# A change to a kernel

A Trainium2 kernel in raw Bass. Each change is traced through the code before it is run; then its result is given, and at the end why.

## The kernel

This version passes the check below. Parts that the changes do not touch are left out, as marked.

~~~python
import math
from contextlib import ExitStack
import numpy as np
import concourse.bass as bass
from concourse import mybir
F32 = mybir.dt.float32
F16 = mybir.dt.float16
I32 = mybir.dt.int32
BF16 = mybir.dt.bfloat16
ALU = mybir.AluOpType
ACT = mybir.ActivationFunctionType
AXX = mybir.AxisListType.X
RMAX = bass.bass_isa.ReduceOp.max
P = 128
HALVES = 2
GOLAY_N, GOLAY_R = 24, 12
XS = 1024.0
CS = 16384.0
WS = 8192.0
EPS = 1e-5
INFO_W = 64
GT = 4
U = 4
FAR = 1 << 20
BLOCKS = (2, 4, 8, 16, 32)
def fourier_constants(E):
    H = E // 2
# ... lines 28 to 38 left out
    C = E // P
# ... lines 40 to 46 left out
def routing_constants(NE, cap, TB):
    pairs = [(a, b) for a in range(NE) for b in range(a + 1, NE)]
    first, second = np.asarray(pairs).T
    q = np.arange(len(pairs))
    ramp = NE - np.arange(NE)
    key = NE * (NE - first) + (NE - second)
    region = q * cap
    carry = np.tile(np.arange(TB) > 0, len(pairs))
    tile = np.arange(P)[:, None] + P * np.arange(2)[None, :]
    not_before = -(np.arange(P)[:, None] >= np.arange(P)[None, :]).astype(np.float64)
    same = np.concatenate([ramp, key, first, second, region, region // P, carry])
    return np.concatenate([np.broadcast_to(same, (P, same.size)), tile, not_before], axis=1)
def build(nc, x_in, W_el, b_el, W_le, b_le, router_w, experts, consts, out):
    B, S, E = x_in.shape
    NE = experts.shape[0]
    N = B * S
    T = N // P
    C = E // P
    H = E // 2
    CH = H // P
    NG = T // GT
    TB = U * GT
    R = T // TB
    NL = NE + GOLAY_N
    LH = 4
    NQ = NE * (NE - 1) // 2
    NT = -(-(T + NQ - 1) // U) * U
    TROWS = NQ * T + 2 * P
# ... lines 75 to 77 left out
    info_dram = nc.dram_tensor("token_info", (N, INFO_W), F32, kind="Internal").ap()
    info_tiles = info_dram.rearrange("(t p) w -> p t w", p=P)
    pair_tokens = nc.dram_tensor("pair_tokens", (TROWS, P), I32, kind="Internal").ap()
    pair_slots = pair_tokens.rearrange("r (c o) -> (r c) o", o=1)
    ctx = ExitStack()
    with ctx:
        def sb(name, shape, dt=F32):
            return ctx.enter_context(nc.sbuf_tensor(name, shape, dt))
        def sem(name):
            return ctx.enter_context(nc.semaphore(name))
# ... lines 88 to 92 left out
        CW = NE + 5 * NQ + NQ * TB + 2 + P
# ... lines 94 to 136 left out
        tile_tok = sb("tile_tok", [P, 2 * P], I32)
        tile_exp = sb("tile_exp", [1, 2, 2 * P], I32)
        gidx = sb("gidx", [P, U], I32)
        sidx = sb("sidx", [P, U], I32)
        small = sb("small", [P, 256])
        psum = ctx.enter_context(nc.psum_tensor("banks", [P, 8, 512], F32))
# ... lines 143 to 178 left out
        def two(t, i):
            return t[:, i:i + 2 * E].rearrange("p (s e) -> p s e", s=2)
        def two16(t, i):
            return t[:, i:i + E].bitcast(F16).rearrange("p (s e) -> p s e", s=2)
        x2 = xb[:, 0:U * E].rearrange("p (s e) -> p s e", s=U)
        raw2, uv2, o2, ysb2, s2, sg2 = (two(xb, U * E + 2 * E * i) for i in range(6))
        t2, z2, g2 = (two(arena, 2 * E * i) for i in range(3))
        hi2, lo2 = (two16(arena, 6 * E + E * i) for i in range(2))
        hl2 = arena[:, 8 * E:10 * E].bitcast(F16).rearrange("p (s v c e) -> p s v c e", s=2, v=2, c=C)
        bT2 = arena[0:96, 10 * E:10 * E + P].bitcast(BF16).rearrange("p (s e) -> p s e", s=2)
        inf2 = arena[:, 11 * E:11 * E + U * INFO_W].rearrange("p (s w) -> p s w", s=U)
        v, at = {}, 0
        for name, m in (("st", 12), ("mv", 4), ("ve", 2), ("sd", 2), ("r0", 2), ("rt", 2), ("mu", 5), ("cnt", 5), ("ly", 5),
                        ("D", 1), ("wD", 1), ("a", 1), ("b", 1), ("arg", C), ("ph", C), ("s1", C), ("q1", C), ("q2", C)):
            v[name] = small[:, at:at + m]
            at += m
        v["st"] = v["st"].rearrange("p (r k) -> p r k", r=2)
        v["mv"] = v["mv"].rearrange("p (r k) -> p r k", r=2)
        def sems(names):
            return [sem(x) for x in names.split()]
        ld_x01, ld_cst, ld_small, ld_router = sems("ld_x01 ld_cst ld_small ld_router")
        ld_w = [sem(f"ld_w{i}") for i in range(LH)]
        ld_x = [sem(f"ld_x{i}") for i in range(U)]
        dch, pch, d_ready, act_setup, filt_ready = sems("vector_chain pool_chain d_ready act_setup filt_ready")
        ident_ready, ones_ready, info_init, zeroed, far_ready, far_stored = sems(
            "ident_ready ones_ready info_init zeroed far_ready far_stored")
        c_mm, c_copied, c_lo_ready, m_mm, wel_ready, m_copied, rt_mm, wcat_raw, wmean_mm, wcat_ready, wle_ready = sems(
            "c_mm c_copied c_lo_ready m_mm wel_ready m_copied rt_mm wcat_raw wmean_mm wcat_ready wle_ready")
        amax_ready, amax_red, wscale_ready, wpm_ready, whi_ready, wlo_ready = sems(
            "amax_ready amax_red wscale_ready wpm_ready whi_ready wlo_ready")
        sort_init, iota_ready = sems("sort_init iota_ready")
        t1_done, t1_copied, mm1_done, latT_copied, back_done, lat_copied = sems(
            "t1_done t1_copied mm1_done latT_copied back_done lat_copied")
        stats_ready, aggr_ready, var_ready, sd_ready, newton, rstd_ready = sems(
            "stats_ready aggr_ready var_ready sd_ready newton rstd_ready")
        route_a, route_c, route_d, dx_ready, exp_ready, corr_ready, bits_copied = sems(
            "route_a route_c route_d dx_ready exp_ready corr_ready bits_copied")
        pairs_ready, rank_mm, slot_ready, scattered, info_ready, info_stored = sems(
            "pairs_ready rank_mm slot_ready scattered info_ready info_stored")
        slot_seen, latT_seen = sems("slot_seen latT_seen")
        rows_ready, rows_loaded, rows_float, rows_turned, exps_mm, tiles_ready = sems(
            "rows_ready rows_loaded rows_float rows_turned exps_mm tiles_ready")
        ld_x2 = [sem(f"ld_x2_{i}") for i in range(U)]
        stored = [sem(f"stored{i}") for i in range(2)]
        inf_init, gidx_ready, sidx_ready, raw_ready, uv_ready, hi_ready, split_ready = sems(
            "inf_init gidx_ready sidx_ready raw_ready uv_ready hi_ready split_ready")
        uvT_done, hl_ready, e_done, t_ready, z_ready, g_ready, y_done, y_copied, s_ready, sg_ready, o_ready = sems(
            "uvT_done hl_ready e_done t_ready z_ready g_ready y_done y_copied s_ready sg_ready o_ready")
        block = ctx.enter_context(nc.Block())
        def after(eng, s, v):
            if isinstance(v, int) and v <= 0:
                return
            eng.wait_ge(s, v)
        def rounds(eng, count, step, head=1):
            for i in range(head):
                for k in range(U):
                    step(i, k)
            with eng.Fori(head, count - 1) as i:
                for k in range(U):
                    step(i, k)
            for k in range(U):
                step(count - 1, k, last=True)
        def at(i, k, ahead):
            return i + (k + ahead) // U, (k + ahead) % U
        def later_than_first(i):
            return not (isinstance(i, int) and i == 0)
        @block.sync
        def _(sp):
# ... lines 247 to 263 left out
            def load(i, k):
                after(sp, t1_done, GT * ((i - 1) * U + k + 1))
                after(sp, stats_ready, (i - 1) * U + k + 1)
                sp.dma_start(xbuf[:, k], x_tiles[:, bass.ds((i * U + k) * GT, GT), :]).then_inc(ld_x[k], 16)
            for k in range(U):
                load(0, k)
# ... lines 270 to 273 left out
        def _(pool):
            G = nc.gpsimd
            n = [0]
            def link(ins):
                n[0] += 1
                ins.then_inc(pch, 1)
                pool.wait_ge(pch, n[0])
            G.memset(wle, 0.0).then_inc(zeroed, 1)
# ... lines 282 to 293 left out
            G.memset(info_bits[:, :, :, GOLAY_N:GOLAY_N + 1], 1.0).then_inc(info_init, 1)
            for half in range(NE // LH):
                pool.wait_ge(amax_ready, LH * (half + 1))
                hs = slice(LH * half, LH * half + LH)
                G.partition_all_reduce(amax_all[:, hs], amax[:, hs], P, RMAX).then_inc(amax_red, 1)
                for e in range(LH * half, LH * half + LH):
                    after(pool, whi_ready, e - 1)
                    after(pool, wlo_ready, e - 1)
                    r, w = raw[:, e % LH], wpm[:, e % 2]
                    G.tensor_tensor(w[:, 0:CH], r[:, 0:CH], r[:, CH:C], ALU.add)
                    G.tensor_tensor(w[:, CH:C], r[:, 0:CH], r[:, CH:C], ALU.subtract).then_inc(wpm_ready, 1)
            def scatter(i):
                pool.wait_ge(slot_ready, i + 1)
                pool.sem_inc(slot_seen, 1)
                for t in range(TB):
                    pool.indirect_dma_start(
                        out=pair_slots, out_offset=bass.IndirectOffsetOnAxis(ap=slot[:, 0, t:t + 1], axis=0),
                        in_=tok[:, 1, t:t + 1], in_offset=None).then_inc(scattered, 16)
            pool.wait_ge(far_stored, 16)
            scatter(0)
# ... lines 314 to 316 left out
            pool.wait_ge(scattered, 16 * T)
            pool.wait_ge(rows_ready, 1)
            for h in range(2):
                pool.indirect_dma_start(out=tokT[:, h], out_offset=None, in_=pair_tokens,
                                        in_offset=bass.IndirectOffsetOnAxis(ap=trow[:, h:h + 1], axis=0)).then_inc(rows_loaded, 16)
            G.memset(arena[:, 11 * E:11 * E + U * INFO_W], 0.0).then_inc(inf_init, 1)
            pool.wait_ge(inf_init, 1)
            pool.wait_ge(info_stored, 16 * R)
            def gather(k):
                tokens = bass.IndirectOffsetOnAxis(ap=gidx[:, k:k + 1], axis=0)
                pool.indirect_dma_start(out=x2[:, k], out_offset=None, in_=x_rows, in_offset=tokens,
                                        bounds_check=N - 1, oob_is_err=False).then_inc(ld_x2[k], 16)
                pool.indirect_dma_start(out=inf2[:, k], out_offset=None, in_=info_dram, in_offset=tokens,
                                        bounds_check=N - 1, oob_is_err=False).then_inc(ld_x2[k], 16)
            def scatter_out(k):
                pool.indirect_dma_start(out=out_rows, out_offset=bass.IndirectOffsetOnAxis(ap=sidx[:, k:k + 1], axis=0),
                                        in_=o2[:, k % 2], in_offset=None,
                                        bounds_check=N - 1, oob_is_err=False).then_inc(stored[k % 2], 16)
            def halves(i, k):
                j, b = i * U + k, k % 2
                pool.wait_ge(ld_x2[k], 32 * (i + 1))
                after(pool, uv_ready, j - 1)
                G.tensor_tensor(raw2[:, b, 0:H], x2[:, k, 0:H], x2[:, k, H:E], ALU.add)
                G.tensor_tensor(raw2[:, b, H:E], x2[:, k, 0:H], x2[:, k, H:E], ALU.subtract).then_inc(raw_ready, 1)
            def step(i, k, last=False):
                j, b = i * U + k, k % 2
                first = not later_than_first(i) and k == 0
                if not first:
                    pool.wait_ge(o_ready, j)
                    pool.wait_ge(sidx_ready, j)
                if not (last and k + 3 >= U):
                    pool.wait_ge(gidx_ready, j + 4)
                if not (last and k + 2 >= U):
                    halves(*at(i, k, 2))
                if not first:
                    scatter_out((k - 1) % U)
                if not (last and k + 3 >= U):
                    gather((k + 3) % U)
                pool.wait_ge(y_copied, j + 1)
                after(pool, sg_ready, j - 1)
                G.tensor_tensor(s2[:, b, 0:H], ysb2[:, b, 0:H], ysb2[:, b, H:E], ALU.add)
                G.tensor_tensor(s2[:, b, H:E], ysb2[:, b, 0:H], ysb2[:, b, H:E], ALU.subtract).then_inc(s_ready, 1)
                pool.wait_ge(sg_ready, j + 1)
                after(pool, stored[b], 16 * (i * (U // 2) + k // 2))
                G.tensor_tensor(o2[:, b], sg2[:, b], x2[:, k], ALU.add).then_inc(o_ready, 1)
            for k in range(3):
                pool.wait_ge(gidx_ready, k + 1)
                gather(k)
            halves(0, 0)
            halves(0, 1)
            rounds(pool, NT // U, step)
            pool.wait_ge(o_ready, NT)
            pool.wait_ge(sidx_ready, NT)
            scatter_out(U - 1)
            for b in range(2):
                pool.wait_ge(stored[b], 16 * (NT // 2))
        @block.scalar
        def _(act):
            act.wait_ge(d_ready, 1)
            nc.scalar.activation(v["sd"], v["ve"], ACT.Sqrt).then_inc(act_setup, 1)
            act.wait_ge(d_ready, 2)
            nc.scalar.activation(v["ly"], v["cnt"], ACT.Ln).then_inc(act_setup, 1)
            act.wait_ge(d_ready, 3)
            nc.scalar.activation(v["s1"], v["arg"], ACT.Sin, scale=0.5)
            nc.scalar.activation(v["q1"], v["arg"], ACT.Sin, scale=0.25)
            nc.scalar.activation(v["q2"], v["ph"], ACT.Sin, scale=0.5).then_inc(act_setup, 1)
            for s in range(2):
                act.wait_ge(c_mm, s + 1)
                cps = psum[:, s].rearrange("p (k h) -> p k h", k=CH)
                nc.scalar.activation(cf[:, s], cps, ACT.Copy)
                nc.scalar.activation(c_hi[:, s], cps, ACT.Copy).then_inc(c_copied, 1)
            act.wait_ge(m_mm, 1)
            nc.scalar.activation(msb, psum[:, 2, 0:C * GOLAY_N].rearrange("p (c n) -> p c n", c=C), ACT.Copy,
                                 scale=1.0 / CS).then_inc(m_copied, 1)
            act.wait_ge(rt_mm, 1)
            nc.scalar.activation(wcat[:, :, 0:NE], psum[:, 3, 0:C * NE].rearrange("p (c n) -> p c n", c=C),
                                 ACT.Copy).then_inc(m_copied, 1)
            for e in range(NE):
                act.wait_ge(wscale_ready, e // LH + 1)
                act.wait_ge(wpm_ready, e + 1)
                nc.scalar.activation(w_hi[:, e], wpm[:, e % 2], ACT.Copy, scale=wscale[:, e:e + 1]).then_inc(whi_ready, 1)
            def turn_copy(i, k, q):
                t = (i * U + k) * GT + q
                act.wait_ge(t1_done, t + 1)
                if q == 0:
                    after(act, mm1_done, i * U + k - 1)
                nc.scalar.activation(xT4[:, k % 2, :, q * P:(q + 1) * P], psum[:, q % 2].rearrange("p (c n) -> p c n", c=C),
                                     ACT.Copy).then_inc(t1_copied, 1)
            def latT_copy(i, k):
                g = i * U + k
                act.wait_ge(mm1_done, g + 1)
                after(act, back_done, g - 1)
                nc.scalar.activation(latT[:, k % 2], psum[:, 2], ACT.Copy).then_inc(latT_copied, 1)
            def exps(n):
                act.wait_ge(dx_ready, n + 1)
                nc.scalar.activation(ex, dl, ACT.Exp)
                nc.scalar.activation(e2, d2, ACT.Exp).then_inc(exp_ready, 1)
            def bits_copy(n):
                act.wait_ge(corr_ready, n + 1)
                after(act, info_stored, 16 * n)
                for c in range(3):
                    last = nc.scalar.activation(info_bits[:, :, c, 0:GOLAY_N], bits.rearrange("p n t -> p t n"), ACT.Copy)
                last.then_inc(bits_copied, 1)
            def info_store(n):
                act.wait_ge(info_ready, n + 1)
                act.wait_ge(bits_copied, n + 1)
                act.dma_start(info_tiles[:, bass.ds(n * TB, TB), :], info[:, :, :]).then_inc(info_stored, 16)
            def step1(i, k, last=False):
                ahead = not (last and k + 1 >= U)
                if later_than_first(i) and k == 1:
                    exps(i - 1)
                if ahead:
                    turn_copy(*at(i, k, 1), 0)
                latT_copy(i, k)
                if later_than_first(i) and k == 1:
                    bits_copy(i - 1)
                if ahead:
                    for q in range(1, GT):
                        turn_copy(*at(i, k, 1), q)
                if k == 2:
                    act.wait_ge(var_ready, i + 1)
                    nc.scalar.activation(rt1[:, 1], rt1[:, 0], ACT.Sqrt).then_inc(sd_ready, 1)
                if later_than_first(i) and k == 3:
                    info_store(i - 1)
            act.wait_ge(far_stored, 16)
            act.wait_ge(info_init, 1)
            for q in range(GT):
                turn_copy(0, 0, q)
            rounds(act, R, step1, head=2)
            exps(R - 1)
            bits_copy(R - 1)
            info_store(R - 1)
            def front(i, k):
                j, b = i * U + k, k % 2
                act.wait_ge(uvT_done, j + 1)
                after(act, y_done, j - 1)
                nc.scalar.activation(hl2[:, b], psum[:, 0].bitcast(F16).rearrange("p (v c n) -> p v c n", v=2, c=C), ACT.Copy)
                nc.scalar.activation(bT2[:, b], psum[0:96, 1, 0:P // 2].bitcast(BF16), ACT.Copy).then_inc(hl_ready, 1)
            def step(i, k, last=False):
                j, b = i * U + k, k % 2
                if not (last and k + 1 >= U):
                    front(*at(i, k, 1))
                act.wait_ge(e_done, 2 * j + 1)
                after(act, z_ready, j - 1)
                nc.scalar.activation(t2[:, b], psum[:, 4 + b], ACT.Identity, scale=inf2[:, k, 3:4],
                                     bias=inf2[:, k, 2:3]).then_inc(t_ready, 1)
                act.wait_ge(z_ready, j + 1)
                after(act, sg_ready, j - 1)
                nc.scalar.activation(g2[:, b], z2[:, b], ACT.Silu).then_inc(g_ready, 1)
                act.wait_ge(y_done, j + 1)
                after(act, s_ready, j - 1)
                nc.scalar.activation(ysb2[:, b], psum[:, 2 + b], ACT.Copy, scale=1.0 / (XS * CS)).then_inc(y_copied, 1)
            front(0, 0)
            rounds(act, NT // U, step)
        @block.vector
        def _(dve):
            n = [0]
            def link(ins):
                n[0] += 1
                ins.then_inc(dch, 1)
                dve.wait_ge(dch, n[0])
            def chain(s, base):
                c = [0]
                def link_in(ins):
                    c[0] += 1
                    ins.then_inc(s, 1)
                    dve.wait_ge(s, base + c[0])
                return link_in
            V = nc.vector
            dve.wait_ge(ld_x01, 16)
# ... lines 487 to 491 left out
            link(last)
            V.tensor_scalar(v["ve"], v["mv"][:, :, 1], EPS, None, ALU.add).then_inc(d_ready, 1)
            dve.wait_ge(act_setup, 1)
            link(V.reciprocal(v["r0"], v["sd"]))
# ... lines 496 to 499 left out
            for r in range(2):
                last = V.tensor_scalar(junk[:, r * E:(r + 1) * E], x01[:, r * E:(r + 1) * E], v["mv"][:, r, 0:1],
                                       v["r0"][:, r:r + 1], ALU.subtract, ALU.mult)
            link(last)
            for c, side in enumerate(BLOCKS):
                last = V.tensor_reduce(v["mu"][:, c:c + 1], junk[:, 0:side * side], AXX, ALU.add)
            link(last)
            for c, side in enumerate(BLOCKS):
                last = V.tensor_scalar(v["mu"][:, c:c + 1], v["mu"][:, c:c + 1], 1.0 / (side * side), None, ALU.mult)
            link(last)
            for c, side in enumerate(BLOCKS):
                link(V.tensor_scalar(x01[:, 0:side * side], junk[:, 0:side * side], v["mu"][:, c:c + 1], 0.0, ALU.is_gt,
                                     ALU.add, accum_out=v["cnt"][:, c:c + 1]))
            V.tensor_scalar(v["cnt"], v["cnt"], 1.0, None, ALU.max).then_inc(d_ready, 1)
            dve.wait_ge(ld_cst, 16)
            dve.wait_ge(act_setup, 2)
# ... lines 516 to 519 left out
            V.tensor_scalar(v["a"], v["D"], 0.5, 1.0, ALU.mult, ALU.add)
            V.tensor_scalar(v["b"], v["D"], 0.1, None, ALU.mult)
            link(V.tensor_tensor(v["ph"], ka, ka, ALU.mult))
            link(V.tensor_tensor(v["wD"], v["wD"], v["D"], ALU.mult))
            V.tensor_scalar(v["arg"], ka, v["a"], v["wD"], ALU.mult, ALU.add)
            link(V.scalar_tensor_tensor(v["ph"], v["ph"], v["b"], ka, ALU.mult, ALU.subtract))
            V.tensor_scalar(v["ph"], v["ph"], v["wD"], None, ALU.add).then_inc(d_ready, 1)
            dve.wait_ge(act_setup, 3)
            V.tensor_tensor(v["q1"], v["q1"], v["q1"], ALU.mult)
# ... lines 529 to 534 left out
            for c in range(C):
                last = V.tensor_scalar(tabf[:, c], tab[:, c], v["q1"][:, c:c + 1], 2.0 * CS, ALU.mult, ALU.mult)
            last.then_inc(filt_ready, 1)
            dve.wait_ge(ld_small, 16 * 8)
            V.tensor_tensor(welpm[:, 0:CH], welraw[:, 0:CH], welraw[:, CH:C], ALU.add)
            V.tensor_tensor(welpm[:, CH:C], welraw[:, 0:CH], welraw[:, CH:C], ALU.subtract).then_inc(wel_ready, 1)
            V.tensor_scalar(bel[:, :], bel[:, :], -1.0, None, ALU.mult)
            V.tensor_tensor(wlpm[:, 0:H], wle[:, 0:H], wle[:, H:E], ALU.add)
# ... lines 543 to 548 left out
            V.tensor_copy(wle3[32:64], wlm[32:64])
            V.tensor_tensor(wle3[64:96], wlr[64:96], wlm[64:96], ALU.subtract).then_inc(wle_ready, 1)
            for s in range(2):
                dve.wait_ge(c_copied, s + 1)
                V.tensor_tensor(c_lo[:, s], psum[:, s].rearrange("p (k h) -> p k h", k=CH), c_hi[:, s],
                                ALU.subtract).then_inc(c_lo_ready, 1)
            V.tensor_copy(nbefore[:, :], nbefore_c)
            V.tensor_copy(used[:, :], region_c).then_inc(sort_init, 1)
# ... lines 557 to 560 left out
            V.tensor_tensor(wcat[:, 0:CH, NE:NL], msb[:, 0:CH], msb[:, CH:C], ALU.add)
            V.tensor_tensor(wcat[:, CH:C, NE:NL], msb[:, 0:CH], msb[:, CH:C], ALU.subtract).then_inc(wcat_raw, 1)
            dve.wait_ge(wmean_mm, 1)
            V.tensor_tensor(wcat[:, :, 0:NL], wcat[:, :, 0:NL], psum[:, 4, 0:NL].unsqueeze(1).broadcast_to([P, C, NL]),
                            ALU.subtract).then_inc(wcat_ready, 1)
            for half_no in range(NE // LH):
                for e in range(LH * half_no, LH * half_no + LH):
# ... lines 568 to 575 left out
                ins = V.tensor_scalar(wscale[:, hs], wscale[:, hs], WS, None, ALU.mult)
                ins.then_inc(wscale_ready, 1)
                dve.wait_ge(wscale_ready, half_no + 1)
                for e in range(LH * half_no, LH * half_no + LH):
                    dve.wait_ge(whi_ready, e + 1)
                    V.scalar_tensor_tensor(w_lo[:, e], wpm[:, e % 2], wscale[:, e:e + 1], w_hi[:, e], ALU.mult,
                                           ALU.subtract).then_inc(wlo_ready, 1)
            def stats(i, k):
                dve.wait_ge(ld_x[k], 16 * (i + 1))
                for q in range(GT):
                    last = V.bn_stats(st6[:, k * GT + q], xbuf[:, k, q])
                last.then_inc(stats_ready, 1)
            def deviations(i):
                dve.wait_ge(stats_ready, U * (i + 1))
                V.tensor_copy(rt1[:, 3], st6[:, :, 0])
                for t in range(TB):
                    last = V.bn_aggr(mv1[:, t], st6[:, t])
                last.then_inc(aggr_ready, 1)
                dve.wait_ge(aggr_ready, i + 1)
                V.tensor_scalar(rt1[:, 0], mv1[:, :, 1], EPS, None, ALU.add).then_inc(var_ready, 1)
                V.tensor_scalar(mean2[:, :], mv1[:, :, 0], 2.0, None, ALU.mult)
            def inverse_root(i):
                ve, sd, r0, rt = (rt1[:, c] for c in range(4))
                link_n = chain(newton, 4 * i)
                dve.wait_ge(sd_ready, i + 1)
                link_n(V.reciprocal(r0, sd))
                link_n(V.tensor_tensor(rt, r0, r0, ALU.mult))
                link_n(V.tensor_tensor(rt, rt, ve, ALU.mult))
                link_n(V.tensor_scalar(rt, rt, -0.5, 1.5, ALU.mult, ALU.add))
                V.tensor_tensor(rstd[:, :], r0, rt, ALU.mult).then_inc(rstd_ready, 1)
            def over(a):
                return a.rearrange("p n t -> p t n")
            def each(a, m):
                return a.unsqueeze(1).broadcast_to([P, m, TB])
            def along(a, m):
                return a.unsqueeze(2).broadcast_to([P, m, TB])
            def choose(n):
# ... lines 613 to 635 left out
                lk(V.tensor_reduce(m2, over(l2), AXX, ALU.max))
                V.tensor_tensor(d2, m2, m1, ALU.subtract).then_inc(dx_ready, 1)
                lk(V.tensor_tensor(eq, l2, each(m2, NE), ALU.is_equal))
                lk(V.tensor_tensor(sc, eq, along(ramp, NE), ALU.mult))
# ... lines 640 to 677 left out
            def place(n):
# ... lines 679 to 681 left out
                dve.wait_ge(rank_mm, n + 1)
                V.tensor_scalar(tokf[:, :], tokf[:, :], float(P * TB), None, ALU.add)
                lk(V.tensor_tensor(totals[:, :, 0], totals[:, :, 0], used[:, :], ALU.add))
                lk(V.tensor_tensor_scan(ranks.rearrange("p q t -> p (q t)"), carry_c, psum[:, 7, 0:NQ * TB], 0.0,
# ... lines 686 to 689 left out
                lk(V.tensor_reduce(slotf, over(slots), AXX, ALU.add))
                after(dve, scattered, 16 * TB * n)
                V.tensor_copy(tok[:, 1, :], tokf[:, :])
                V.tensor_copy(slot[:, 0, :], slotf).then_inc(slot_ready, 1)
            def step1(i, k, last=False):
                later = later_than_first(i)
                if not (last and k + 1 >= U):
                    stats(*at(i, k, 1))
                if later and k == 0:
                    choose(i - 1)
                if later and k == 2:
                    weigh(i - 1)
                if k == 2:
                    deviations(i)
                if later and k == 3:
                    place(i - 1)
                if k == 3:
# ... lines 707 to 717 left out
            V.memset(tcmp[:, :, NQ:NQ + 1], 0.0)
            link(V.tensor_tensor(count, used[:, :], region_c, ALU.subtract))
            link(V.tensor_scalar(tiles, count, 1.0 / P, (P - 1) / (2.0 * P), ALU.mult, ALU.add))
            link(V.tensor_scalar(tiles, tiles, 8388608.0, None, ALU.add))
            link(V.tensor_scalar(tiles, tiles, 8388608.0, None, ALU.subtract))
            link(V.tensor_tensor_scan(end, tmul[:, 0], tiles, 0.0, ALU.mult, ALU.add))
            link(V.tensor_tensor(end, end, tiles, ALU.subtract))
            V.tensor_tensor(count, row_c, end, ALU.subtract)
            link(V.tensor_tensor(tcmp[:, :, 0:NQ], tile_c.unsqueeze(2).broadcast_to([P, 2, NQ]),
                                 end.unsqueeze(1).broadcast_to([P, 2, NQ]), ALU.is_ge))
            link(V.tensor_tensor(tone[:, :, :], tcmp[:, :, 0:NQ], tcmp[:, :, 1:NQ + 1], ALU.subtract))
            for c, values in enumerate((first_c, second_c, count)):
                link(V.tensor_tensor(tmul[:, :, :], tone[:, :, :], values.unsqueeze(1).broadcast_to([P, 2, NQ]), ALU.mult))
                link(V.tensor_reduce(tval[:, c], tmul[:, :, :], AXX, ALU.add))
            V.tensor_tensor(trow[:, :], tval[:, 2], tile_c, ALU.add).then_inc(rows_ready, 1)
            dve.wait_ge(exps_mm, 1)
            V.tensor_copy(tile_exp[:, :, :], psum[0:1, 1, 0:4 * P].rearrange("o (v t) -> o v t", v=2)).then_inc(tiles_ready, 1)
            dve.wait_ge(rows_loaded, 32)
            V.tensor_copy(tokTf[:, :, :], tokT[:, :, :]).then_inc(rows_float, 1)
            dve.wait_ge(rows_turned, 1)
            V.tensor_copy(tile_tok[:, :], psum[:, 0, 0:2 * P]).then_inc(tiles_ready, 1)
            def gidx_copy(i, k):
                V.tensor_copy(gidx[:, k:k + 1], tile_tok[:, bass.ds(i * U + k, 1)]).then_inc(gidx_ready, 1)
            def split(i, k):
                j, b = i * U + k, k % 2
                dve.wait_ge(raw_ready, j + 1)
                after(dve, uvT_done, j - 1)
                V.tensor_scalar(uv2[:, b, 0:H], raw2[:, b, 0:H], inf2[:, k, 0:1], inf2[:, k, 1:2], ALU.subtract, ALU.mult)
                V.tensor_scalar(uv2[:, b, H:E], raw2[:, b, H:E], inf2[:, k, 1:2], None, ALU.mult).then_inc(uv_ready, 1)
                dve.wait_ge(uv_ready, j + 1)
                V.tensor_copy(hi2[:, b], uv2[:, b]).then_inc(hi_ready, 1)
                dve.wait_ge(hi_ready, j + 1)
                V.tensor_tensor(lo2[:, b], uv2[:, b], hi2[:, b], ALU.subtract).then_inc(split_ready, 1)
            def step(i, k, last=False):
                j, b = i * U + k, k % 2
                if not (last and k + 2 >= U):
                    split(*at(i, k, 2))
                if not last:
                    gidx_copy(*at(i, k, 4))
                dve.wait_ge(e_done, 2 * j + 2)
                dve.wait_ge(t_ready, j + 1)
                after(dve, g_ready, j - 1)
                V.scalar_tensor_tensor(z2[:, b], psum[:, 6 + b], inf2[:, k, 4:5], t2[:, b], ALU.mult,
                                       ALU.add).then_inc(z_ready, 1)
                dve.wait_ge(s_ready, j + 1)
                dve.wait_ge(g_ready, j + 1)
                after(dve, o_ready, j - 1)
                V.tensor_tensor(sg2[:, b], s2[:, b], g2[:, b], ALU.mult).then_inc(sg_ready, 1)
                V.tensor_copy(sidx[:, k:k + 1], tile_tok[:, bass.ds(j, 1)]).then_inc(sidx_ready, 1)
            dve.wait_ge(tiles_ready, 2)
            for k in range(U):
                gidx_copy(0, k)
            split(0, 0)
            split(0, 1)
            rounds(dve, NT // U, step)
        @block.tensor
        def _(pe):
            mm = nc.tensor.matmul
            pe.wait_ge(ident_ready, 2)
            pe.wait_ge(ld_router, 16)
            for c in range(C):
                last = nc.tensor.transpose(psum[:, 3, c * NE:(c + 1) * NE], rtr[:, c * P:(c + 1) * P], ident[0:NE, 0:NE])
            last.then_inc(rt_mm, 1)
            pe.wait_ge(filt_ready, 1)
            for s in range(2):
                for ih in range(CH):
                    for kc in range(CH):
# ... lines 785 to 803 left out
            def turn(i, k, q):
                t = (i * U + k) * GT + q
                if q == 0:
                    pe.wait_ge(ld_x[k], 16 * (i + 1))
                after(pe, t1_copied, t - 1)
                for c in range(C):
                    last = nc.tensor.transpose(psum[:, q % 2, c * P:(c + 1) * P], xbuf[:, k, q, c * P:(c + 1) * P], ident[:, :])
                last.then_inc(t1_done, 1)
            def logits(i, k):
                g = i * U + k
                pe.wait_ge(t1_copied, GT * (g + 1))
                after(pe, latT_copied, g)
                for c in range(C):
                    last = mm(psum[:, 2], wcat[:, c], xT4[:, k % 2, c], start=(c == 0), stop=(c == C - 1))
                last.then_inc(mm1_done, 1)
            def turn_back(i, k):
                pe.wait_ge(latT_copied, i * U + k + 1)
                after(pe, lat_copied, 2 * i)
                pe.sem_inc(latT_seen, 1)
                for q in range(GT):
                    t = k * GT + q
                    col = t % (TB // 2) * NL
                    last = nc.tensor.transpose(psum[:, 4 + t // (TB // 2), col:col + NL], latT[0:NL, k % 2, q * P:(q + 1) * P],
                                               ident[0:NL, 0:NL])
                last.then_inc(back_done, 1)
            def rank(n):
                pe.wait_ge(pairs_ready, n + 1)
                onehot = pairs.rearrange("p q t -> p (q t)")
                mm(psum[:, 6, 0:NQ * TB], nbefore[:, :], onehot, start=True, stop=True)
                mm(psum[:, 7, 0:NQ * TB], ones[:, :], onehot, start=True, stop=True).then_inc(rank_mm, 1)
            def step1(i, k, last=False):
                ahead = not (last and k + 1 >= U)
                nxt = at(i, k, 1)
                if ahead:
                    turn(*nxt, 0)
# ... lines 839 to 843 left out
                if ahead:
                    turn(*nxt, 3)
                if later_than_first(i) and k == 2:
                    rank(i - 1)
            pe.wait_ge(sort_init, 1)
# ... lines 849 to 860 left out
            for h in range(2):
                last = nc.tensor.transpose(psum[:, 0, h * P:(h + 1) * P], tokTf[:, h], ident[:, :])
            last.then_inc(rows_turned, 1)
            pe.wait_ge(tiles_ready, 2)
            pe.wait_ge(wlo_ready, NE)
            def front(i, k):
                j, b = i * U + k, k % 2
                pe.wait_ge(split_ready, j + 1)
                after(pe, hl_ready, j)
                nc.tensor.transpose(psum[0:96, 1, 0:P // 2].bitcast(BF16), inf2[:, k, 16:64].bitcast(BF16), ident_b[:, :])
                turned = psum[:, 0].bitcast(F16).rearrange("p (v c n) -> p v c n", v=2, c=C)
                for v_, part in enumerate((hi2, lo2)):
                    for c in range(C):
                        last = nc.tensor.transpose(turned[:, v_, c], part[:, b, c * P:(c + 1) * P], ident_h[:, :])
                last.then_inc(uvT_done, 1)
            def step(i, k, last=False):
                j, b = i * U + k, k % 2
                which = [pe.value_load(tile_exp[0:1, c, bass.ds(j, 1)], min_val=0, max_val=NE - 1) for c in range(2)]
                if not (last and k + 1 >= U):
                    front(*at(i, k, 1))
                pe.wait_ge(hl_ready, j + 1)
                hi, lo = hl2[:, b, 0], hl2[:, b, 1]
                for c_, e in enumerate(which):
                    ps = psum[:, 4 + 2 * c_ + b]
                    after(pe, z_ready, j - 1)
                    for c in range(C):
                        wh = w_hi[:, bass.ds(e, 1), c].rearrange("p o n -> p (o n)")
                        wl = w_lo[:, bass.ds(e, 1), c].rearrange("p o n -> p (o n)")
                        mm(ps, hi[:, c], wh, start=(c == 0), stop=False)
                        mm(ps, hi[:, c], wl, start=False, stop=False)
                        end = mm(ps, lo[:, c], wh, start=False, stop=(c == C - 1))
                    end.then_inc(e_done, 1)
                after(pe, y_copied, j - 1)
                yb = psum[:, 2 + b]
                mm(yb, bT2[:, b], wle3[:, :], start=True, stop=False)
                for s in range(2):
                    ys = yb[:, s * H:(s + 1) * H]
                    for kc in range(CH):
                        c = s * CH + kc
                        mm(ys, hi[:, c], c_hi[:, s, kc], start=False, stop=False)
                        mm(ys, hi[:, c], c_lo[:, s, kc], start=False, stop=False)
                        end = mm(ys, lo[:, c], c_hi[:, s, kc], start=False, stop=(s == 1 and kc == CH - 1))
                end.then_inc(y_done, 1)
            front(0, 0)
            rounds(pe, NT // U, step)
_INS = ["L0_attn_x", "L0_attn_W_el", "L0_attn_b_el", "L0_attn_W_le", "L0_attn_b_le", "L0_ffn_router_w",
        "L0_ffn_expert_weights"]
def kernel(**inputs):
    import concourse.bacc as bacc
    from concourse.bass_utils import run_bass_kernel_spmd as run
    nc = bacc.Bacc("TRN2", target_bir_lowering=False, num_devices=1)
    arrays, args = {}, []
    for name in _INS:
        a = np.ascontiguousarray(inputs[name])
        arrays[f"in_{name}"] = a
        args.append(nc.dram_tensor(f"in_{name}", a.shape, mybir.dt.from_np(a.dtype), kind="ExternalInput").ap())
# ... lines 917 to 921 left out
    args.append(nc.dram_tensor("in_consts", table.shape, F32, kind="ExternalInput").ap())
    args.append(nc.dram_tensor("out_0", shape, F32, kind="ExternalOutput").ap())
# ... lines 924 to 927 left out
~~~

## The check

Each version is built for the chip and then run in the instruction-level simulator with its race detector on. The run must end, and the outputs must be finite and agree with the reference within bounds. A version can fail by a data race, a semaphore race, a deadlock, NaN or inf, wrong values, a read of memory that it has not written, or a refusal by the build. The simulator fills memory that was never written with NaN and refuses most reads of bytes that still belong to an earlier tile.

## Change 1, to the kernel above

~~~diff
--- before.py
+++ after.py
@@ -215,7 +215,7 @@
             "route_a route_c route_d dx_ready exp_ready corr_ready bits_copied")
         pairs_ready, rank_mm, slot_ready, scattered, info_ready, info_stored = sems(
             "pairs_ready rank_mm slot_ready scattered info_ready info_stored")
-        slot_seen, latT_seen = sems("slot_seen latT_seen")
+        slot_seen, latT_seen, o_seen = sems("slot_seen latT_seen o_seen")
         rows_ready, rows_loaded, rows_float, rows_turned, exps_mm, tiles_ready = sems(
             "rows_ready rows_loaded rows_float rows_turned exps_mm tiles_ready")
         ld_x2 = [sem(f"ld_x2_{i}") for i in range(U)]
@@ -332,42 +332,23 @@
                 pool.indirect_dma_start(out=out_rows, out_offset=bass.IndirectOffsetOnAxis(ap=sidx[:, k:k + 1], axis=0),
                                         in_=o2[:, k % 2], in_offset=None,
                                         bounds_check=N - 1, oob_is_err=False).then_inc(stored[k % 2], 16)
-            def halves(i, k):
-                j, b = i * U + k, k % 2
-                pool.wait_ge(ld_x2[k], 32 * (i + 1))
-                after(pool, uv_ready, j - 1)
-                G.tensor_tensor(raw2[:, b, 0:H], x2[:, k, 0:H], x2[:, k, H:E], ALU.add)
-                G.tensor_tensor(raw2[:, b, H:E], x2[:, k, 0:H], x2[:, k, H:E], ALU.subtract).then_inc(raw_ready, 1)
             def step(i, k, last=False):
                 j, b = i * U + k, k % 2
-                first = not later_than_first(i) and k == 0
-                if not first:
-                    pool.wait_ge(o_ready, j)
-                    pool.wait_ge(sidx_ready, j)
-                if not (last and k + 3 >= U):
-                    pool.wait_ge(gidx_ready, j + 4)
-                if not (last and k + 2 >= U):
-                    halves(*at(i, k, 2))
-                if not first:
-                    scatter_out((k - 1) % U)
-                if not (last and k + 3 >= U):
-                    gather((k + 3) % U)
-                pool.wait_ge(y_copied, j + 1)
-                after(pool, sg_ready, j - 1)
-                G.tensor_tensor(s2[:, b, 0:H], ysb2[:, b, 0:H], ysb2[:, b, H:E], ALU.add)
-                G.tensor_tensor(s2[:, b, H:E], ysb2[:, b, 0:H], ysb2[:, b, H:E], ALU.subtract).then_inc(s_ready, 1)
                 pool.wait_ge(sg_ready, j + 1)
                 after(pool, stored[b], 16 * (i * (U // 2) + k // 2))
                 G.tensor_tensor(o2[:, b], sg2[:, b], x2[:, k], ALU.add).then_inc(o_ready, 1)
-            for k in range(3):
+                pool.wait_ge(sidx_ready, j + 1)
+                if not last:
+                    pool.wait_ge(gidx_ready, j + U + 1)
+                pool.wait_ge(o_ready, j + 1)
+                pool.sem_inc(o_seen, 1)
+                if not last:
+                    gather(k)
+                scatter_out(k)
+            for k in range(U):
                 pool.wait_ge(gidx_ready, k + 1)
                 gather(k)
-            halves(0, 0)
-            halves(0, 1)
             rounds(pool, NT // U, step)
-            pool.wait_ge(o_ready, NT)
-            pool.wait_ge(sidx_ready, NT)
-            scatter_out(U - 1)
             for b in range(2):
                 pool.wait_ge(stored[b], 16 * (NT // 2))
         @block.scalar
@@ -454,18 +435,18 @@
                 nc.scalar.activation(bT2[:, b], psum[0:96, 1, 0:P // 2].bitcast(BF16), ACT.Copy).then_inc(hl_ready, 1)
             def step(i, k, last=False):
                 j, b = i * U + k, k % 2
-                if not (last and k + 1 >= U):
-                    front(*at(i, k, 1))
                 act.wait_ge(e_done, 2 * j + 1)
                 after(act, z_ready, j - 1)
                 nc.scalar.activation(t2[:, b], psum[:, 4 + b], ACT.Identity, scale=inf2[:, k, 3:4],
                                      bias=inf2[:, k, 2:3]).then_inc(t_ready, 1)
+                if not (last and k + 1 >= U):
+                    front(*at(i, k, 1))
                 act.wait_ge(z_ready, j + 1)
                 after(act, sg_ready, j - 1)
                 nc.scalar.activation(g2[:, b], z2[:, b], ACT.Silu).then_inc(g_ready, 1)
                 act.wait_ge(y_done, j + 1)
                 after(act, s_ready, j - 1)
-                nc.scalar.activation(ysb2[:, b], psum[:, 2 + b], ACT.Copy, scale=1.0 / (XS * CS)).then_inc(y_copied, 1)
+                nc.scalar.activation(ysb2[:, b, 0:H], psum[:, 2 + b, H:E], ACT.Copy, scale=1.0 / (XS * CS)).then_inc(y_copied, 1)
             front(0, 0)
             rounds(act, NT // U, step)
         @block.vector
@@ -740,30 +721,40 @@
                 V.tensor_copy(gidx[:, k:k + 1], tile_tok[:, bass.ds(i * U + k, 1)]).then_inc(gidx_ready, 1)
             def split(i, k):
                 j, b = i * U + k, k % 2
+                dve.wait_ge(ld_x2[k], 32 * (i + 1))
+                V.tensor_tensor(raw2[:, b, 0:H], x2[:, k, 0:H], x2[:, k, H:E], ALU.add).then_inc(raw_ready, 1)
+                V.tensor_tensor(uv2[:, b, H:E], x2[:, k, 0:H], x2[:, k, H:E], ALU.subtract)
                 dve.wait_ge(raw_ready, j + 1)
+                V.tensor_scalar(uv2[:, b, 0:H], raw2[:, b, 0:H], inf2[:, k, 0:1], None, ALU.subtract).then_inc(uv_ready, 1)
+                dve.wait_ge(uv_ready, j + 1)
                 after(dve, uvT_done, j - 1)
-                V.tensor_scalar(uv2[:, b, 0:H], raw2[:, b, 0:H], inf2[:, k, 0:1], inf2[:, k, 1:2], ALU.subtract, ALU.mult)
-                V.tensor_scalar(uv2[:, b, H:E], raw2[:, b, H:E], inf2[:, k, 1:2], None, ALU.mult).then_inc(uv_ready, 1)
-                dve.wait_ge(uv_ready, j + 1)
-                V.tensor_copy(hi2[:, b], uv2[:, b]).then_inc(hi_ready, 1)
+                V.tensor_scalar(hi2[:, b], uv2[:, b], inf2[:, k, 1:2], None, ALU.mult).then_inc(hi_ready, 1)
                 dve.wait_ge(hi_ready, j + 1)
-                V.tensor_tensor(lo2[:, b], uv2[:, b], hi2[:, b], ALU.subtract).then_inc(split_ready, 1)
+                V.scalar_tensor_tensor(lo2[:, b], uv2[:, b], inf2[:, k, 1:2], hi2[:, b], ALU.mult,
+                                       ALU.subtract).then_inc(split_ready, 1)
             def step(i, k, last=False):
                 j, b = i * U + k, k % 2
+                dve.wait_ge(t_ready, j + 1)
+                after(dve, g_ready, j - 1)
+                dve.wait_ge(e_done, 2 * j + 2)
+                V.scalar_tensor_tensor(z2[:, b], psum[:, 6 + b], inf2[:, k, 4:5], t2[:, b], ALU.mult,
+                                       ALU.add).then_inc(z_ready, 1)
                 if not (last and k + 2 >= U):
                     split(*at(i, k, 2))
                 if not last:
-                    gidx_copy(*at(i, k, 4))
-                dve.wait_ge(e_done, 2 * j + 2)
-                dve.wait_ge(t_ready, j + 1)
-                after(dve, g_ready, j - 1)
-                V.scalar_tensor_tensor(z2[:, b], psum[:, 6 + b], inf2[:, k, 4:5], t2[:, b], ALU.mult,
-                                       ALU.add).then_inc(z_ready, 1)
+                    gidx_copy(i + 1, k)
+                if later_than_first(i):
+                    dve.wait_ge(stored[b], 16 * ((i - 1) * (U // 2) + k // 2 + 1))
+                dve.wait_ge(y_copied, j + 1)
+                for half, sign in enumerate((ALU.add, ALU.subtract)):
+                    ins = V.scalar_tensor_tensor(s2[:, b, half * H:(half + 1) * H], psum[:, 2 + b, 0:H], 1.0 / (XS * CS),
+                                                 ysb2[:, b, 0:H], ALU.mult, sign)
+                ins.then_inc(s_ready, 1)
+                V.tensor_copy(sidx[:, k:k + 1], tile_tok[:, bass.ds(j, 1)]).then_inc(sidx_ready, 1)
+                after(dve, o_ready, j - 1)
+                dve.wait_ge(g_ready, j + 1)
                 dve.wait_ge(s_ready, j + 1)
-                dve.wait_ge(g_ready, j + 1)
-                after(dve, o_ready, j - 1)
                 V.tensor_tensor(sg2[:, b], s2[:, b], g2[:, b], ALU.mult).then_inc(sg_ready, 1)
-                V.tensor_copy(sidx[:, k:k + 1], tile_tok[:, bass.ds(j, 1)]).then_inc(sidx_ready, 1)
             dve.wait_ge(tiles_ready, 2)
             for k in range(U):
                 gidx_copy(0, k)
@@ -876,13 +867,9 @@
             def step(i, k, last=False):
                 j, b = i * U + k, k % 2
                 which = [pe.value_load(tile_exp[0:1, c, bass.ds(j, 1)], min_val=0, max_val=NE - 1) for c in range(2)]
-                if not (last and k + 1 >= U):
-                    front(*at(i, k, 1))
-                pe.wait_ge(hl_ready, j + 1)
                 hi, lo = hl2[:, b, 0], hl2[:, b, 1]
-                for c_, e in enumerate(which):
+                def expert(c_, e):
                     ps = psum[:, 4 + 2 * c_ + b]
-                    after(pe, z_ready, j - 1)
                     for c in range(C):
                         wh = w_hi[:, bass.ds(e, 1), c].rearrange("p o n -> p (o n)")
                         wl = w_lo[:, bass.ds(e, 1), c].rearrange("p o n -> p (o n)")
@@ -890,7 +877,14 @@
                         mm(ps, hi[:, c], wl, start=False, stop=False)
                         end = mm(ps, lo[:, c], wh, start=False, stop=(c == C - 1))
                     end.then_inc(e_done, 1)
-                after(pe, y_copied, j - 1)
+                after(pe, t_ready, j - 1)
+                pe.wait_ge(hl_ready, j + 1)
+                expert(0, which[0])
+                if not (last and k + 1 >= U):
+                    front(*at(i, k, 1))
+                after(pe, z_ready, j - 1)
+                expert(1, which[1])
+                after(pe, s_ready, j - 1)
                 yb = psum[:, 2 + b]
                 mm(yb, bT2[:, b], wle3[:, :], start=True, stop=False)
                 for s in range(2):
~~~

### Trace

1. The diff, hunk by hunk.
- Semaphores: adds `o_seen`.
- Pool: removes `halves` and the `s2` adds. A step is now `o2`, waits, `sem_inc(o_seen)`, `gather(k)`, `scatter_out(k)`. The prologue gathers four slots.
- ACT: `front(j+1)` moves behind `t2`. `ysb2` keeps only columns 0:H, taken from PSUM H:E of bank 2+b.
- DVE: `split` now forms `raw2` and `uv2` from `x2` and folds the scale into `hi2`/`lo2`. `step` is reordered, makes `s2` from bank 2+b, waits on `stored[b]`, and copies `sidx` before `sg2`.
- PE: expert 0, then front(j+1), then expert 1, then y. The guards become `t_ready`, `z_ready`, `s_ready`.
- Partly left out: choose, fourier_constants, kernel, place, step1, weigh. They are not guessed at.

2. Do the `gidx` counts agree? DVE gives 4 increments in its prologue and one per non-last step, so after step j the count is j+5. Pool waits `gidx_ready, j + U + 1` = j+5. At j=0 that is 5, the copy for tile 4. In the last round both the copy and the gather are skipped. Overwriting `gidx[:, k]` in step j needs tile j's gather finished. `dve.wait_ge(ld_x2[k], 32 * (i + 1))` in split(j) ran in step j-2 or the prologue, and 32 covers both DMAs.

3. Can `ld_x2[k]` be met by mixed increments? The next gather into slot k is issued after `o_ready` j+1, hence after `sg_ready` j+1. DVE passed its wait for tile j before that. Only one pair is in flight per slot.

4. Does `gather(k)` overwrite live data? Readers of `x2[:, k]` are split(j) and the `o2` add. DVE completes split(j) before its later sg(j), and `pool.wait_ge(o_ready, j + 1)` covers the add. Readers of `inf2[:, k]` are:
- split(j) and z(j) on DVE, earlier than sg(j);
- t2(j) on ACT, seen through `t_ready`;
- the transpose in front(j) on PE, seen through `uvT_done`, `hl_ready`, `e_done`.

All precede `sg_ready` j+1. The fourth prologue gather writes xb[3E:4E]. It stands behind `info_stored, 16 * R` and the `gidx_ready` waits, exactly where slots 0 to 2 already stood.

5. Is `sidx` safe? DVE overwrites `sidx[:, k]` for tile j after `stored[b]` reaches 16*((i-1)*2 + k//2 + 1). For i=1, k=2 (j=6) that is 32, which means scatters of tiles 0 and 2, and tile 2 is the last reader of sidx[2]. Could tile 4's increments fill the count, as a shared DMA semaphore allows? Pool waits `stored[b]` 16*(i*2+k//2) before `o2`: for tile 4 that is 32 before its `o2`, hence before its scatter. One scatter is in flight per semaphore, so the full count is unambiguous. At i=0 nothing has been read. The final wait 16*(NT//2) matches NT scatters over two semaphores.

6. Same-engine hazards in `split`. The Trainium skill's Vector engine page warns that a same-engine read after write needs a semaphore. raw2 to uv2: `wait_ge(raw_ready, j+1)`. Both uv2 halves to hi2: the increment is on the second write and the queue is strict FIFO, then `wait_ge(uv_ready, j+1)`. hi2 to lo2: `hi_ready`. Writing `uv2` now precedes the `uvT_done` wait, so is lo2(j) still reading uv2[b] when split(j+2) starts? Step j first waits `e_done, 2*j+2`; those matmuls needed `hl_ready` j+1, which needed `split_ready` j+1. Tile j's split has finished. `hi2`/`lo2` are rewritten after `uvT_done` j'-1 = j+1, the front of tile j. That closes.

7. Values. Before: (raw-m)*r and raw*r. Now uv holds raw-m and raw; `hi2` = uv*r rounded to fp16, and `lo2` = uv*r - hi2. The same quantities. `s2`: P0*c + P1*c and P0*c - P1*c, with in0 the PSUM half 0:H and `ysb2` the scaled H:E half. Operand order `ALU.mult, sign` gives in0*scalar minus in1, the form that `w_lo` uses. Neither the unused `ysb2[:, b, H:E]` nor `raw2[:, b, H:E]` is read any longer.

8. Operand rules. Each new DVE instruction has at most one PSUM input, with outputs in SBUF. All tiles start at partition 0, so quadrants agree. Pool touches no PSUM.

9. PSUM banks.
- Bank 4+b: ACT reads it for tile j; PE rewrites at j+2 after `t_ready` j+1.
- Bank 6+b: DVE is the reader; PE waits `z_ready` j+1 at tile j+2.
- Bank 2+b: ACT reads after `y_done`, DVE reads after `y_copied` j+1, PE rewrites after `s_ready` j+1. ACT and DVE are never in it together.
- Banks 0 and 1: front still waits `hl_ready`. Transposing between the two experts clears written-bits only there, while the expert groups sit in 4+b and 6+b.

10. Buffers reused every second tile. `s2[b]`: its earlier reader sg(j-2) is covered, since ACT waited `sg_ready` j-1 before g(j), ahead of `y_copied` j+1. `ysb2[b]`: ACT waits `s_ready` j-1. `g2`: `sg_ready` j-1. `sg2`: `o_ready` j-1. `z2`: `g_ready` j-1. `hl2`/`bT2`: `y_done` j'-1. `s2` to `sg2` has `s_ready` j+1.

11. Can the new order hang? Trip 0:
- DVE splits 0 and 1, PE front(0), ACT front(0), PE expert 0, ACT t2(0).
- PE front(1) uses split 1; PE then runs expert 1 and y(0).
- DVE z(0), split(2) from a prologue gather, then gidx.
- ACT front(1), g(0), ysb(0); DVE s, sidx, sg; Pool o2, gather tile 4, scatter 0.

Middle trip j=6: split(8) needs the gather that Pool issued in step 4, which needs sg(4), sidx 5 and gidx 9, all from DVE step 4. ACT front(7) needs `uvT_done` 8 and `y_done` 6; PE front(7) needs split(7) from DVE step 5. DVE waits `stored[0]` for tile 2, issued in Pool step 2.

Last round: k=2 and 3 skip split, k=3 skips fronts, and no gathers are issued. Every wait points to an earlier action, and the Pool tail still drains `stored`.

12. `o_seen` is only incremented; no wait uses it. `raw_ready` and `s_ready` changed engine wholly, so neither has two incrementing engines.

13. Weighing. No fault is found. The riskiest new access is the immediate `gather(k)` into `x2`/`inf2`, closed by `pool.wait_ge(o_ready, j + 1)` behind `sg_ready`. Next is the early write of `uv2`, closed by `dve.wait_ge(e_done, 2 * j + 2)`. The forecast is a pass, with some doubt left for the loop's register expressions and the parts left out.

Verdict before the run: it passes the check (chance of passing: 90 in 100).

### Result

The version passed the check.

## Why change 1 passed

A near version failed with a data race:

~~~text
RaceCondition: Single-core race (core 0)
WRITE(sidx) without proper synchronization with prior op READ(sidx) that updates stored1 to 1216, but this WRITE only waited on stored1 >= 1200.
Prior Instruction I-561 :  PL DMACopy out=[dt.float32@out_0_set:[[512, 16384], [1, 512]]] in=[dt.float32@xbuf_set+4608:[[8192, 128], [1, 512]], dt.int32@sidx_set+3:[[4, 128], [1, 1]], R[Pool_val_16383_559]] queue=qPoolDynamic mode=Copy oob_is_err=False cce_op=AluOpType.bypass single_packet=False ant_dge_precooked=False  update:S[stored1]+=16
Current Instruction I-2392 : DVE TensorCopy out=[dt.int32@sidx_set+3:[[4, 128], [1, 1]]] in=[dt.int32@tile_tok_set+155:[[256, 128], [1, 1]]]  update:S[sidx_ready]++1
~~~

From that version to this one:

~~~diff
--- before.py
+++ after.py
@@ -744,5 +744,6 @@
                 if not last:
                     gidx_copy(i + 1, k)
-                V.tensor_copy(sidx[:, k:k + 1], tile_tok[:, bass.ds(j, 1)]).then_inc(sidx_ready, 1)
+                if later_than_first(i):
+                    dve.wait_ge(stored[b], 16 * ((i - 1) * (U // 2) + k // 2 + 1))
                 dve.wait_ge(y_copied, j + 1)
                 for half, sign in enumerate((ALU.add, ALU.subtract)):
@@ -750,4 +751,5 @@
                                                  ysb2[:, b, 0:H], ALU.mult, sign)
                 ins.then_inc(s_ready, 1)
+                V.tensor_copy(sidx[:, k:k + 1], tile_tok[:, bass.ds(j, 1)]).then_inc(sidx_ready, 1)
                 after(dve, o_ready, j - 1)
                 dve.wait_ge(g_ready, j + 1)
~~~

The easiest place to break was the reuse of `sidx[:, k]`. DVE writes it for tile j while the scatter of tile j-4 may still read it.

The message shows the count. The write reads `tile_tok` element 155, so i=38, k=3, b=1. The scatter that used column 3 before is tile 151, the 76th on `stored[1]`, which brings it to 1216. The near version's copy had only 1200 behind it. The added wait evaluates to 16*(37*2+1+1) = 1216, and the copy now follows it.

In the kernel before the change, the copy stood after `after(dve, o_ready, j - 1)`. That covers tile j-2's `o2`, whose own `stored[b]` wait covers scatter j-4. The near version's copy stood before that wait at step j. Its `split` normally supplied a substitute: its `ld_x2` wait covers the gather issued after `o2` of tile j-2. In the last round `if not (last and k + 2 >= U)` drops it. That tile 155 lies there is likely, since NE is not printed.

The rule comes from the message and the code: wait for the full count of the last reader. The Trainium skill's DMA page adds that only the full increment means completion. The Pool wait before each `o2` leaves one scatter in flight per semaphore.

The trace in hindsight. The forecast was right. Step 5 decided it: it names tile j-4's scatter as the last reader of the column, computes 32 for j=6, and shows that one scatter per semaphore is in flight. The same formula gives 1216 for tile 155, the value in the message. Step 13 ranks `gather(k)` and the early `uv2` write as riskiest, while the near run failed at `sidx`; the count of the wait that closes it was nevertheless worked out in step 5. The result settles the doubt over the loop's register expressions for this run in the simulator, and shows no failure from the left-out parts. The chip itself was not run.

To carry over. When a write to a DMA's offset buffer is moved ahead of a compute wait, compute the completion count of that column's last reader and find a wait for it before the write, including in the last round where skipped calls take their waits with them.
